# A change to a kernel

A Trainium2 kernel in Tile. Each change is traced through the code before it is run; then its result is given, and at the end why.

## The inputs

From the reference program:

~~~python
kernel_name = 'mk_prb_d1_jaxref_r4_bec8d0'
~~~

The reference program's inputs, by name, type and shape:

~~~text
L0_attn_x: float32 [4, 2048, 256]
L0_attn_Wq: float32 [256, 1024]
L0_attn_Wk: float32 [256, 1024]
L0_attn_Wv: float32 [256, 512]
L0_attn_Wo: float32 [512, 256]
L0_attn_Wg: float32 [256, 8]
L0_attn_bg: float32 [8]
L0_attn_Wog: float32 [256, 512]
L0_ffn_gate_w: float32 [64, 256]
L0_ffn_gate_bias: float32 [64]
L0_ffn_w_gate: float32 [64, 256, 128]
L0_ffn_w_up: float32 [64, 256, 128]
L0_ffn_w_down: float32 [64, 128, 256]
~~~

## The kernel

This version passes the check below. Parts that the changes do not touch are left out, as marked.

~~~python
from contextlib import ExitStack
import concourse.bass as bass
import concourse.tile as tile
from concourse import mybir
from concourse.masks import make_identity
from concourse._compat import with_exitstack
F32 = mybir.dt.float32
F32R = mybir.dt.float32r
F16 = mybir.dt.float16
BF16 = mybir.dt.bfloat16
I32 = mybir.dt.int32
AF = mybir.ActivationFunctionType
ALU = mybir.AluOpType
AX = mybir.AxisListType
PSUM = bass.MemoryType.PSUM
DRAM = bass.MemoryType.DRAM
P = 128
NT = 8192
NTL = NT // 128
D = 256
SEQ = 2048
H, DK, DV = 8, 128, 64
E, CAP, I = 64, 256, 128
G, TG, K = 8, 4, 8
SCALE = 2.5
GATE_NORM = 16.0
EPS = 1e-5
RT = 4
RB = RT * P
NB = NT // RB
S = 256
NS = NT // S
NCK = S // P
XW = D + E
ROWS = NT + P
UMIN = -40.0
SMIN = 4.248354255291589e-18
LMIN = -104.0
BIG = 1e30
XFIT = 2.0 ** 10
QFIT = 2.0 ** -14
KFIT = 2.0 ** -11
VFIT = 2.0 ** -14
FULL = 1024.0
NONE = -3e4
GQ = 4
Q = P // GQ
DGROUPS = ((0, 1), (1, 1), (2, 2), (4, 4), (8, 4), (12, 4))
TOGETHER = ((17, 21), (21, 25), (25, 29), (29, 31))
STEPS = 12
NF = 4
AHEAD = 2
EXPERTS = 4.8
def bc(ap, axis, n):
    a = ap.unsqueeze(axis)
    shape = list(a.shape)
    shape[axis] = n
    return a.to_broadcast(shape)
@with_exitstack
def gla_moe_kernel(ctx: ExitStack, tc: tile.TileContext, x, Wq, Wk, Wv, Wo, Wg, bg, Wog,
# ... lines 61 to 64 left out
    const = ctx.enter_context(tc.tile_pool(name="const", bufs=1))
    wts = ctx.enter_context(tc.tile_pool(name="wts", bufs=1))
    dram = ctx.enter_context(tc.tile_pool(name="dram", bufs=1, space=DRAM))
    xw_d = dram.tile([ROWS, XW], F32, name="xw_d")
    cnt_d = dram.tile([(NTL + 1) * E, P], F16, name="cnt_d")
    xT_d = [dram.tile([P, RT, 2, 2, P], F16, name=f"xT_d{b}") for b in range(NB)]
    el_d = [dram.tile([n * H * RT, P], F32, name=f"el_d{b}") for b, n in DGROUPS]
    at_d = [dram.tile([(s1 - s0) * S, D], F32, name=f"at_d{s0}") for s0, s1 in TOGETHER]
    la_d = [dram.tile([GQ, n * RT * H, P], F32, name=f"la_d{b}") for b, n in DGROUPS]
    ident = const.tile([P, P], F32, name="ident")
    make_identity(nc, ident)
    identh = const.tile([P, P], F16, name="identh")
    nc.vector.tensor_copy(identh, ident)
    setup = ExitStack()
    tmpc = setup.enter_context(tc.tile_pool(name="tmpc", bufs=1))
    ones = tmpc.tile([P, P], F32, name="ones")
    nc.vector.memset(ones, 1.0)
    u_le = const.tile([P, P], F32, name="u_le")
    nc.gpsimd.affine_select(out=u_le, in_=ones, pattern=[[1, P]], compare_op=ALU.is_ge,
                            fill=0.0, base=0, channel_multiplier=-1)
    u_gt = const.tile([P, P], F32, name="u_gt")
    nc.gpsimd.affine_select(out=u_gt, in_=ones, pattern=[[-1, P]], compare_op=ALU.is_gt,
                            fill=0.0, base=0, channel_multiplier=1)
    w_end = const.tile([P, NB, RT, H], F32, name="w_end")
    nl = const.tile([P, NB, RT, H], F32, name="nl")
    idx = const.tile([P, E, 2], I32, name="idx")
    cex = const.tile([P, E], F32, name="cex")
    slot = const.tile([P, 2], F32, name="slot")
    srow = const.tile([P, CAP], F16, name="srow")
    dd_t = [const.tile([P, NF, P + 2], F16, name=f"dd{i}") for i in range(2)]
    later_ = const.tile([P, P], F32, name="later")
# ... lines 96 to 99 left out
    made = {}
    WQ, WK, WV, WOG, GATE, WG = range(6)
    sq = const.tile([P, 6], F32, name="sq")
    nc.vector.memset(sq, 0.0)
    fit = const.tile([P, 6], F32, name="fit")
    unfit = const.tile([P, 6], F32, name="unfit")
    undo = const.tile([P, 1], F32, name="undo")
    def squares(j, t):
        n = t.shape[1] * t.shape[2]
        junk = stg1.tile([P, n], BF16, tag="junk", name="junk")
        nc.scalar.activation(junk, t.rearrange("p c n -> p (c n)"), AF.Square, accum_out=sq[:, j:j + 1])
    def fit_scales(js, tot):
        n = js.stop - js.start
        n2 = stg1.tile([P, n], F32, tag="n2", name="n2")
        nc.vector.tensor_reduce(n2, tot, axis=AX.X, op=ALU.add)
        y = stg1.tile([P, n], I32, tag="y", name="y")
        nc.vector.tensor_scalar(y, n2.bitcast(I32), 24, None, ALU.logical_shift_right)
        nc.vector.tensor_scalar(fit[:, js].bitcast(I32), y, -2.0 ** 23, 204 * 2.0 ** 23, ALU.mult, ALU.add)
        nc.vector.tensor_scalar(unfit[:, js].bitcast(I32), y, 2.0 ** 23, 40 * 2.0 ** 23, ALU.mult, ALU.add)
    def fit_small(j0, j1):
        js = slice(j0, j1)
        tot = ps["pj"].tile([P, j1 - j0], F32, tag="pj", name="tot")
        for k, u in enumerate((u_le, u_gt)):
            nc.tensor.matmul(tot, lhsT=u, rhs=sq[:, js], start=(k == 0), stop=(k == 1))
        fit_scales(js, tot.unsqueeze(2))
    staged = [0]
    grams = {}
    def load_weight(name, j, w, n, pause=False):
        parts = []
        for i, c in enumerate(range(0, n, 512)):
            staged[0] += 1
            pool, tag = ((qk, "k"), (qk, "qt"), (ktp, "kt"))[staged[0] % 3]
            t = pool.tile([P, 2, 512], F32, tag=tag, name=f"{name}_f{i}")
            parts.append((slice(c, c + 512), t))
            def load(t=t, c=c):
                nc.sync.dma_start(out=t, in_=w.rearrange("(c p) n -> p c n", p=P)[:, :, c:c + 512])
            if not (pause and c):
                load()
        hl = tuple(wts.tile([P, 2, n], F16, name=f"{name}_{k}") for k in "hl")
        raw[name] = (j, parts) + hl
        return load
    def gram(name, half=None):
        j, parts = raw[name][:2]
        if half != 1:
            grams[name] = ps["pj"].tile([P, P], F32, tag="pj", name="gram")
        for i, (_, t) in enumerate(parts):
            if half in (None, i):
                for c in range(2):
                    for n in range(0, 512, P):
                        made["gram"] = nc.tensor.matmul(
                            grams[name], lhsT=t[:, c, n:n + P], rhs=t[:, c, n:n + P], start=(i + c + n == 0),
                            stop=(i + c == len(parts) and n == 512 - P)).ins
    def fit_weight(name):
        j = raw[name][0]
        s2 = stg1.tile([P, P], F32, tag="s2", name="s2")
        nc.vector.tensor_tensor(s2, grams[name], ident, ALU.mult)
        tot = ps["pj"].tile([P, P], F32, tag="pj", name="tot")
        for k, u in enumerate((u_le, u_gt)):
            made["tot"] = nc.tensor.matmul(tot, lhsT=u, rhs=s2, start=(k == 0), stop=(k == 1)).ins
        fit_scales(slice(j, j + 1), tot)
    def split(hi, lo, t, scale):
        return (nc.scalar.activation(hi, t, AF.Copy, scale=scale).ins,
                nc.vector.scalar_tensor_tensor(lo, in0=t, scalar=scale, in1=hi,
                                               op0=ALU.mult, op1=ALU.subtract).ins)
    def split_weight(name, half=None):
        j, parts, hi, lo = raw[name]
        for i, (cs_, t) in enumerate(parts):
            if half in (None, i):
                made["hi " + name], made["lo " + name] = split(hi[:, :, cs_], lo[:, :, cs_], t, fit[:, j:j + 1])
        if half != 1:
            wparts[name] = (hi, lo)
    def split_wo(t):
        nc.vector.tensor_tensor(undo, unfit[:, WQ:WQ + 1], unfit[:, WK:WK + 1], ALU.mult)
        nc.vector.tensor_tensor(undo, undo, unfit[:, WV:WV + 1], ALU.mult)
        nc.vector.tensor_scalar(undo, undo, 0.5 / (QFIT * KFIT * VFIT), None, ALU.mult)
        hi = wts.tile([P, 4, D], F32R, name="wo_h")
        lo = wts.tile([P, 4, D], F32R, name="wo_l")
        split(hi, lo, t, undo)
        wparts["wo"] = (hi, lo)
        yield True
    xsp = ctx.enter_context(tc.tile_pool(name="xsp", bufs=2))
    qk = ctx.enter_context(tc.tile_pool(name="qk", bufs=2))
    ktp = ctx.enter_context(tc.tile_pool(name="ktp", bufs=2))
    elp = ctx.enter_context(tc.tile_pool(name="elp", bufs=3))
    ogp = ctx.enter_context(tc.tile_pool(name="ogp", bufs=2))
    lap = ctx.enter_context(tc.tile_pool(name="lap", bufs=6))
    vp_ = ctx.enter_context(tc.tile_pool(name="vp", bufs=3))
    smp = ctx.enter_context(tc.tile_pool(name="smp", bufs=4))
    w2 = ctx.enter_context(tc.tile_pool(name="w2", bufs=2))
    w1 = ctx.enter_context(tc.tile_pool(name="w1", bufs=1))
    ps_at = ctx.enter_context(tc.tile_pool(name="ps_at", bufs=1, space=PSUM))
    ps = {}
    def share_banks(n):
        if ps:
            ps.pop("stack").close()
        ps["stack"] = ctx.enter_context(ExitStack())
        ps["pj"] = ps["stack"].enter_context(tc.tile_pool(name=f"ps_pj{n}", bufs=n, space=PSUM))
        ps["mo"] = ps["stack"].enter_context(tc.tile_pool(name=f"ps_mo{n}", bufs=6 - n, space=PSUM))
    share_banks(4)
    def product(out_, a, b, first=True, last=True):
        nc.tensor.matmul(out_, lhsT=a[0], rhs=b[0], start=first, stop=False)
        nc.tensor.matmul(out_, lhsT=a[0], rhs=b[1], start=False, stop=False)
        return nc.tensor.matmul(out_, lhsT=a[1], rhs=b[0], start=False, stop=last).ins
    routing = ExitStack()
    r2 = routing.enter_context(tc.tile_pool(name="r2", bufs=2))
    r3 = routing.enter_context(tc.tile_pool(name="r3", bufs=3))
    dk = routing.enter_context(tc.tile_pool(name="dk", bufs=1))
    t5 = routing.enter_context(tc.tile_pool(name="t5", bufs=4))
    r1 = routing.enter_context(tc.tile_pool(name="r1", bufs=1))
    stg = routing.enter_context(tc.tile_pool(name="stg", bufs=1))
    stg1 = routing.enter_context(tc.tile_pool(name="stg1", bufs=1))
    tq = r1.tile([P, GQ, P], F32, name="tq")
    for g in range(GQ):
        nc.vector.tensor_scalar(tq[:, g], u_le, u_le[:, g * Q:g * Q + 1], None, ALU.subtract)
    uq = r1.tile([P, P], F32, name="uq")
    nc.vector.tensor_tensor(uq.rearrange("p (g i) -> p g i", g=GQ), bc(u_le[:, 0:P:Q], 2, Q),
                            u_le.rearrange("p (g i) -> p g i", g=GQ), ALU.subtract)
    lad = r1.tile([P, RT, P], BF16, name="lad")
    nc.vector.memset(lad, 1.0)
    nc.vector.tensor_copy(lad[:, 0], u_le)
    sloti = r1.tile([P, 2], I32, name="sloti")
    nc.gpsimd.iota(sloti, pattern=[[P, 2]], base=0, channel_multiplier=1)
    nc.vector.tensor_copy(slot, sloti)
    srowi = r1.tile([P, CAP], I32, name="srowi")
# ... lines 224 to 230 left out
    zcnt = r1.tile([E, P], F16, name="zcnt")
    nc.vector.memset(zcnt, 0.0)
    lastc = r1.tile([E, NTL + 1], F16, name="lastc")
    nc.vector.memset(lastc[:, 0:1], 0.0)
    tri = r1.tile([P, G, G], F32, name="tri")
# ... lines 236 to 239 left out
    gwz = r1.tile([P, 2, 2, E + H], F16, name="gwz")
    gbias = r1.tile([P, E], F32, name="gbias")
    brow = r1.tile([P, H], F32, name="brow")
    zs = r1.tile([P, NB, RT, H], F32, name="zs")
    sg = r1.tile([P, NB, RT, H], F32, name="sg")
    batch = {}
    def load_x(b):
        rows = slice(b * RB, (b + 1) * RB)
        xt = r2.tile([P, RT, D], F32, name="xt")
        src = xf[rows, :].rearrange("(t p) d -> p t d", p=P)
        n = 2 if b == 0 else RT
        for t in range(0, RT, n):
            nc.sync.dma_start(out=xt[:, t:t + n], in_=src[:, t:t + n])
        batch[b] = {"xt": xt}
    def turn_tokens(x16, xT):
        for t in range(0, RT, 2):
            tp = ps["mo"].tile([P, 2, 2, 2, P], F16, tag="mo", name="tp")
            for t2 in range(2):
                for a in range(2):
                    for c in range(2):
                        nc.tensor.transpose(tp[:, t2, a, c, :], x16[:, t + t2, a, c * P:(c + 1) * P], identh)
            nc.vector.tensor_copy(xT[:, t:t + 2], tp)
    def front(b):
        rows = slice(b * RB, (b + 1) * RB)
        xt = batch[b].pop("xt")
        st = r2.tile([P, RT, 6], F32, name="st")
        mv = r2.tile([P, RT, 2], F32, name="mv")
        for t in range(RT):
            nc.vector.bn_stats(out=st[:, t, :], in_=xt[:, t, :])
        for t in range(RT):
            nc.vector.bn_aggr(out=mv[:, t, :], in_=st[:, t, :])
        va = r2.tile([P, RT], F32, name="va")
        nc.vector.tensor_scalar(va, mv[:, :, 1], EPS, XFIT ** -2, ALU.add, ALU.mult)
        yi = r2.tile([P, RT], I32, name="yi")
        nc.vector.tensor_scalar(yi, va.bitcast(I32), 1, None, ALU.logical_shift_right)
        rstd = r2.tile([P, RT], F32, name="rstd")
        nc.vector.tensor_scalar(rstd.bitcast(I32), yi, -1.0, float(0x5f3759df), ALU.mult, ALU.add)
        yield True
        nt = r2.tile([P, RT], F32, name="nt")
        nb = r2.tile([P, RT], F32, name="nb")
        x16 = r1.tile([P, RT, 2, D], F16, name="x16")
        flat = x16.rearrange("p t a d -> p t (a d)")
        xT = r2.tile([P, RT, 2, 2, P], F16, name="xT")
        if b < 2:
            for _ in range(3):
                nc.vector.tensor_tensor(nt, rstd, rstd, ALU.mult)
                nc.vector.scalar_tensor_tensor(nt, in0=nt, scalar=-0.5, in1=va, op0=ALU.mult, op1=ALU.mult)
                nc.vector.scalar_tensor_tensor(rstd, in0=nt, scalar=1.5, in1=rstd, op0=ALU.add, op1=ALU.mult)
            nc.vector.scalar_tensor_tensor(nb, in0=mv[:, :, 0], scalar=-1.0, in1=rstd,
                                           op0=ALU.mult, op1=ALU.mult)
        else:
            for _ in range(3):
                nc.gpsimd.tensor_tensor(nt, rstd, rstd, ALU.mult)
                nc.gpsimd.tensor_tensor(nt, nt, va, ALU.mult)
                nc.gpsimd.tensor_scalar(nt, nt, -0.5, 1.5, ALU.mult, ALU.add)
                nc.gpsimd.tensor_tensor(rstd, rstd, nt, ALU.mult)
            nc.gpsimd.tensor_tensor(nb, mv[:, :, 0], rstd, ALU.mult)
            nc.gpsimd.tensor_scalar(nb, nb, -1.0, None, ALU.mult)
        if b < 2:
            for t in range(RT):
                made["hi"] = nc.scalar.activation(x16[:, t, 0, :], xt[:, t, :], AF.Identity,
                                                  bias=nb[:, t:t + 1], scale=rstd[:, t:t + 1]).ins
                xn = t5.tile([P, D], F32, tag="t5", name="xn")
                with tc.issue_after(made["xn"]) if b == 0 and t == 2 else ExitStack():
                    nc.vector.tensor_scalar(xn, xt[:, t, :], rstd[:, t:t + 1], nb[:, t:t + 1], ALU.mult, ALU.add)
                made["xn"] = nc.vector.tensor_tensor(x16[:, t, 1, :], xn, x16[:, t, 0, :], ALU.subtract).ins
        else:
            yield True
            for t in range(RT):
                nc.scalar.activation(xt[:, t, :], xt[:, t, :], AF.Identity,
                                     bias=nb[:, t:t + 1], scale=rstd[:, t:t + 1])
            yield True
            nc.scalar.copy(x16[:, :, 0, :], xt)
            nc.gpsimd.tensor_tensor(x16[:, :, 1, :], xt, x16[:, :, 0, :], ALU.subtract)
        if b < 2:
            turn_tokens(x16, xT)
        made["xw"] = nc.sync.dma_start(out=xw_d[rows, 0:D].rearrange("(t p) d -> p t d", p=P),
                                       in_=flat.bitcast(F32)).ins
        yield True
        if b >= 2:
            turn_tokens(x16, xT)
            yield True
        stored = nc.sync.dma_start(out=xT_d[b], in_=xT)
        with tc.issue_after(stored.ins):
            nc.sync.dma_start(out=of[rows, :], in_=xf[rows, :])
        batch[b]["xT"] = xT
        if 0 < b < NB - 1:
            load_x(b + 1)
        for _ in range(5 if b > 2 else 1):
            yield True
        lg = ps["mo"].tile([P, RT, E + H], F32, tag="mo", name="lg")
        for t in range(RT):
            for c in range(2):
                made["lg"] = product(lg[:, t, :], (xT[:, t, 0, c, :], xT[:, t, 1, c, :]),
                                     (gwz[:, 0, c, :], gwz[:, 1, c, :]), c == 0, c == 1)
# ... lines 335 to 338 left out
        sc = r3.tile([P, RT, E], F32, name="sc")
        nc.scalar.activation(sc, lg[:, :, 0:E], AF.Sigmoid, scale=unfit[:, GATE:GATE + 1])
        batch[b]["sc"] = sc
        yield True
    def decays(gi):
        b0, nb_ = DGROUPS[gi]
        n = nb_ * H * RT
        z = zs[:, b0:b0 + nb_].rearrange("p b t h -> p (b t h)")
        sm = sg[:, b0:b0 + nb_].rearrange("p b t h -> p (b t h)")
        nc.vector.tensor_scalar(sm, sm, SMIN, None, ALU.max)
        made["ln"] = nc.scalar.activation(sm, sm, AF.Ln).ins
        nc.vector.tensor_scalar(z, z, -UMIN, 0.0, ALU.add, ALU.min)
        nc.vector.tensor_scalar(z, z, LMIN - UMIN, None, ALU.max)
        yield True
        nc.vector.tensor_tensor(z, z, sm, ALU.add)
        yield True
        cs = ps["mo"].tile([P, 3, n], F32, tag="mo", name="cs")
        for k, u in enumerate((u_gt, u_le, uq)):
            made["cs"] = nc.tensor.matmul(cs[:, k, :], lhsT=u, rhs=z, start=True, stop=True).ins
        le = dk.tile([P, n], F32, tag="le", name="le")
        nc.scalar.activation(le, cs[:, 1], AF.Exp)
        made["exp"] = nc.scalar.activation(w_end[:, b0:b0 + nb_].rearrange("p b t h -> p (b t h)"),
                                           cs[:, 0], AF.Exp).ins
        made["lt2"] = nc.vector.tensor_copy(nl[:, b0:b0 + nb_].rearrange("p b t h -> p (b t h)"), cs[:, 2]).ins
        yield True
        ep = ps["mo"].tile([n, P], F32, tag="mo", name="ep")
        nc.tensor.transpose(ep, le, ident)
        els = dk.tile([n, P], F32, tag="ls", name="els")
        nc.vector.tensor_copy(els, ep)
        nc.sync.dma_start(out=el_d[gi], in_=els)
        lp = ps["mo"].tile([n, GQ, P], F32, tag="mo", name="lap")
        made["ltp"] = nc.tensor.matmul(lp.rearrange("n g i -> n (g i)"), lhsT=z,
                                       rhs=tq.rearrange("p g i -> p (g i)"), start=True, stop=True).ins
        las = dk.tile([n, GQ, P], F32, tag="las", name="las")
        made["lts"] = nc.vector.tensor_copy(las, lp).ins
        made["lt"] = nc.sync.dma_start(out=la_d[gi].rearrange("g n i -> n g i"), in_=las).ins
        yield True
    def back(b):
        rows = slice(b * RB, (b + 1) * RB)
        sc = batch[b]["sc"]
        sfc = r1.tile([P, RT * G, G], F32, name="sfc")
        nc.gpsimd.tensor_tensor(sfc.rearrange("p (t g) k -> p t (g k)", t=RT), sc,
                                bc(gbias, 1, RT), ALU.add)
        h1 = r1.tile([P, RT * G, 4], F32, name="h1")
        l1 = r1.tile([P, RT * G, 4], F32, name="l1")
        nc.vector.tensor_tensor(h1, sfc[:, :, 0:4], sfc[:, :, 4:8], ALU.max)
        nc.vector.tensor_tensor(l1, sfc[:, :, 0:4], sfc[:, :, 4:8], ALU.min)
        hi, lo = h1, l1
        for n in (2, 1):
            h2 = r1.tile([P, RT * G, n], F32, name=f"h2_{n}")
            m2 = r1.tile([P, RT * G, n], F32, name=f"m2_{n}")
            l2 = r1.tile([P, RT * G, n], F32, name=f"l2_{n}")
            nc.vector.tensor_tensor(h2, hi[:, :, 0:n], hi[:, :, n:2 * n], ALU.max)
            nc.vector.tensor_tensor(l2, lo[:, :, 0:n], lo[:, :, n:2 * n], ALU.max)
            nc.vector.tensor_tensor(m2, hi[:, :, 0:n], hi[:, :, n:2 * n], ALU.min)
            nc.vector.tensor_tensor(l2, l2, m2, ALU.max)
            hi, lo = h2, l2
        gs = r1.tile([P, RT, G], F32, name="gs")
        nc.vector.tensor_tensor(gs.rearrange("p t g -> p (t g)"), hi[:, :, 0], lo[:, :, 0], ALU.add)
        yield True
        ga = bc(gs, 2, G)
        gb = bc(gs, 3, G)
        cg = t5.tile([P, RT, G, G], F32, tag="t5", name="cg")
        ce = t5.tile([P, RT, G, G], F32, tag="t5", name="ce")
        nc.vector.tensor_tensor(cg, ga, gb, ALU.is_gt)
        nc.vector.tensor_tensor(ce, ga, gb, ALU.is_equal)
        nc.gpsimd.tensor_tensor(ce, ce, bc(tri, 1, RT), ALU.mult)
        nc.gpsimd.tensor_tensor(cg, cg, ce, ALU.add)
        rank = r1.tile([P, RT * G], F32, name="rank")
        nc.vector.tensor_reduce(rank, cg.rearrange("p t a b -> p (t a) b"), AX.X, ALU.add)
        gm = r1.tile([P, RT * G], F32, name="gm")
        nc.vector.tensor_scalar(gm, rank, TG - 0.5, None, ALU.is_lt)
        pen = r1.tile([P, RT * G], F32, name="pen")
        nc.vector.tensor_scalar(pen, gm, BIG, -BIG, ALU.mult, ALU.add)
        tmp = t5.tile([P, RT * G, G], F32, tag="t5", name="tmp")
        nc.gpsimd.tensor_tensor(tmp, sfc, bc(gm, 2, G), ALU.mult)
        nc.gpsimd.tensor_tensor(tmp, tmp, bc(pen, 2, G), ALU.add)
        yield True
        tmf = tmp.rearrange("p (t g) k -> p t (g k)", t=RT)
        m8 = r1.tile([P, RT, 8], F32, name="m8")
        rep = t5.tile([P, RT, E], F32, tag="t5", name="rep")
        for t in range(RT):
            nc.vector.max(out=m8[:, t, :], in_=tmf[:, t, :])
        for t in range(RT):
            nc.vector.match_replace(out=rep[:, t, :], in_to_replace=m8[:, t, :],
                                    in_values=tmf[:, t, :], imm_value=-3e38)
        sel = r2.tile([P, RT, E], BF16, name="sel")
        nc.vector.tensor_tensor(sel, tmf, rep, ALU.not_equal)
        yield True
        cp = ps["mo"].tile([E, RT, P], F32, tag="mo", name="cp")
        for t in range(RT):
# ... lines 430 to 432 left out
        seen = r2.tile([E, 1], F32, name="seen")
        cr = r2.tile([E, RT, P], F16, name="cr")
        if b == 0:
            nc.vector.tensor_copy(seen, cp[:, RT - 1, P - 1:P])
            nc.vector.tensor_scalar(cr, cp, FULL, None, ALU.min)
        else:
            nc.vector.tensor_scalar(seen, cp[:, RT - 1, P - 1:P], batch["seen"], None, ALU.add)
            nc.vector.tensor_scalar(cr, cp, batch["seen"], FULL, ALU.add, ALU.min)
        batch["seen"] = seen
        nc.gpsimd.tensor_copy(lastc[:, 1 + b * RT:1 + (b + 1) * RT], cr[:, :, P - 1])
        nc.sync.dma_start(
            out=cnt_d[(1 + b * RT) * E:(1 + (b + 1) * RT) * E, :].rearrange("(t e) i -> e t i", e=E), in_=cr)
        yield True
        ws = t5.tile([P, RT, E], F32, tag="t5", name="ws")
        nc.gpsimd.tensor_tensor(ws, sc, sel, ALU.mult)
        wsum = r1.tile([P, RT], F32, name="wsum")
        nc.vector.tensor_reduce(wsum, ws, AX.X, ALU.add)
        nc.vector.tensor_scalar(wsum, wsum, 1e-20, XFIT ** 2 / (SCALE * 0.5), ALU.add, ALU.mult)
        wr = r1.tile([P, RT], F32, name="wr")
        nc.vector.reciprocal(wr, wsum)
        nc.gpsimd.tensor_tensor(ws, ws, bc(wr, 2, E), ALU.mult)
        nc.sync.dma_start(out=xw_d[rows, D:XW].rearrange("(t p) e -> p t e", p=P), in_=ws)
        yield True
        del batch[b]
        yield True
    def lists():
        lct = ps["mo"].tile([NTL, E], F16, tag="mo", name="lct")
        nc.tensor.transpose(lct, lastc[:, 0:NTL], identh[0:E, 0:E])
        nc.vector.tensor_copy(cex[0:NTL], lct)
        yield True
    moe = {}
    def in_turn(issue):
        with tc.issue_after(moe["turn"]) if "turn" in moe else ExitStack():
            moe["turn"] = issue().ins
        return moe["turn"]
    def steps(g):
        both = []
        for t in range(2):
            c = moe["m1"].tile([NTL, NF, P], F16, name=f"c{t}")
            nc.sync.dma_start(out=c, in_=cnt_d[t * E:(t + NTL) * E, :].rearrange(
                "(t e) i -> t e i", e=E)[:, g * NF:(g + 1) * NF, :])
            both.append(c)
        nc.vector.tensor_tensor(dd_t[g % 2][0:NTL, :, 0:P], both[1], both[0], ALU.subtract)
    def find(e):
        m2 = moe["m2"]
        before = m2.tile([P, CAP], F16, name="before")
        nc.vector.tensor_scalar(before, srow, cex[:, e:e + 1], None, ALU.is_ge)
        row = ps["mo"].tile([P, 2, P + 1], F32, tag="mo", name="row")
# ... lines 481 to 483 left out
        le_ = m2.tile([P, 2, P], F16, name="le_")
        place = m2.tile([P, 2], F32, name="place")
# ... lines 486 to 489 left out
    def look(e):
        if e < E:
            if e % NF == 0:
                steps(e // NF)
            find(e)
    def fetch(e):
        xe = moe["w4"].tile([P, 2, XW], F32, name="xe", bufs=5)
        for f in range(2):
            in_turn(lambda: nc.gpsimd.indirect_dma_start(
                out=xe[:, f, :], out_offset=None, in_=xw_d[:, :],
                in_offset=bass.IndirectOffsetOnAxis(ap=idx[:, e, f:f + 1], axis=0)))
        return dict(xe=xe)
    def expert_weights(e, m):
        w = moe["w4"].tile([P, 6, I], F32, name="w", bufs=3)
        nc.sync.dma_start(out=w[:, 0:2], in_=w_gate[e].rearrange("(c p) i -> p c i", p=P))
        nc.sync.dma_start(out=w[:, 2:4], in_=w_up[e].rearrange("(c p) i -> p c i", p=P))
        made["w"] = nc.sync.dma_start(out=w[:, 4:6].rearrange("p c i -> p (c i)"), in_=w_down[e]).ins
        m["w"] = w
    def expert_in(e, m):
        xt = ps["mo"].tile([P, 2, 2, 2, P], F16, tag="mo", name="xet")
# ... lines 510 to 516 left out
        wh = w3.tile([P, 6, I], F32R, name="wh")
        wl = w3.tile([P, 6, I], F32R, name="wl")
        nc.scalar.copy(wh, m["w"])
        x2 = m1.tile([P, 2, 2, 2, P], F32R, name="xe2")
# ... lines 521 to 523 left out
    def expert_mid(e, m):
        wh, wl, xh, xl = m["wh"], m["wl"], m["xh"], m["xl"]
        gu = ps["mo"].tile([P, 2, CAP], F32, tag="mo", name="gu")
# ... lines 527 to 530 left out
        hs = moe["m1"].tile([P, CAP], F32, name="hs")
# ... lines 532 to 536 left out
    def expert_split(e, m):
        hh = moe["m2"].tile([P, CAP], F32R, name="hh")
        hl = moe["m2"].tile([P, CAP], F32R, name="hl")
        nc.scalar.copy(hh, m["hs"])
        moe["late"].append((nc.vector, hl, m["hs"], hh))
        m["h"] = (hh, hl)
    def expert_out(e, m):
        wh, wl = (m[k][:, 4:6].rearrange("p c i -> p (c i)") for k in ("wh", "wl"))
        hh, hl = m["h"]
        yp = ps["mo"].tile([P, 2, D], F32, tag="mo", name="yp")
        for f in range(2):
            fs = slice(f * P, (f + 1) * P)
            product(yp[:, f, :], (hh[:, fs], hl[:, fs]), (wh, wl))
        y = moe["m2"].tile([P, 2, D], F32, name="y", bufs=4)
        for f in range(2):
            nc.scalar.activation(y[:, f, :], yp[:, f, :], AF.Copy, scale=m["xe"][:, f, D + e:D + e + 1])
        m["y"] = y
    adds = []
    def behind_adds(ins):
        for a in adds[-2:]:
            tc.add_manual_dep(ins, a.name, mybir.DependencyInfo(
                mybir.DependencyClass.Sync, mybir.DependencyReason.DATA), reason="adds")
    def expert_add(e, m):
        two = [in_turn(lambda: nc.gpsimd.indirect_dma_start(
            out=of, out_offset=bass.IndirectOffsetOnAxis(ap=idx[:, e, f:f + 1], axis=0),
            in_=m["y"][:, f, :], in_offset=None, compute_op=ALU.add,
            bounds_check=NT - 1, oob_is_err=False)) for f in range(2)]
        for ins in two:
            behind_adds(ins)
        tc.declare_no_dep(two[1], two[0], reason="the halves of an expert share no row")
        adds.extend(two)
    expert_stages = [expert_weights, expert_in, expert_mid, expert_out, expert_add]
    def expert_late():
        for eng, lo, full, hi in moe["late"]:
            eng.tensor_tensor(lo, full, hi, ALU.subtract)
        moe["late"] = []
    def expert_step(new):
# ... lines 574 to 576 left out
        if new and moe["next"] < E:
            e = moe["next"]
            moe["at"].append([e, fetch(e), 0])
            moe["next"] += 1
            look(e + AHEAD + 1)
        mids = []
        for it in q:
# ... lines 584 to 587 left out
            if st == 2:
                mids.append((e, m))
            it[2] += 1
        for e, m in mids:
            expert_split(e, m)
        moe["at"] = [it for it in moe["at"] if it[2] < len(expert_stages)]
    side = []
    clock = [0]
    owed = [0.4]
    anchor = []
    def step():
        now = clock[0]
        clock[0] += 1
        with ExitStack() as es:
            if len(anchor) > 1:
                es.enter_context(tc.issue_after(anchor[-2]))
            for it in list(side):
                if it[0] <= now and next(it[1], None) is None:
                    side.remove(it)
        if "at" in moe:
            owed[0] += EXPERTS / STEPS
            new = owed[0] >= 1.0
            if new:
                owed[0] -= 1.0
            expert_late()
            if new or moe["next"] >= E:
                expert_step(new)
    blk = {}
    def begin_block(s):
        blk[s] = dict(el=[None, None], wall=[None, None], q=[None, None], k=[None, None], kt=[None, None],
                      v=[None] * NCK, vw=[None] * NCK, oT=[None] * NCK)
        blk[s]["aux"] = nc.gpsimd if s < NB else nc.vector
        b, c0 = s // 2, (s % 2) * NCK
        if s == 0:
            xs = batch[0]["xT"][:, 0:NCK]
        else:
            xs = xsp.tile([P, NCK, 2, 2, P], F16, name="xs")
            nc.sync.dma_start(out=xs, in_=xT_d[b][:, c0:c0 + NCK])
        blk[s]["x"] = xs[:, :, 0], xs[:, :, 1]
    def load_la(s, half, ck):
        b, c = s // 2, (s % 2) * NCK + ck
        la = lap.tile([P, 4, P], F32, name="la")
        gi = max(i for i, g in enumerate(DGROUPS) if g[0] <= b)
        r = ((b - DGROUPS[gi][0]) * RT + c) * H + half * 4
        src = la_d[gi][:, r:r + 4, :].rearrange("g h i -> g (h i)")
        for g in range(GQ):
            blk[s]["loaded"] = nc.sync.dma_start(out=la[g * Q:(g + 1) * Q].rearrange("p h i -> p (h i)"),
                                                 in_=src[g].partition_broadcast(Q))
        blk[s]["la", half, ck] = la
    def load_el(s, half):
        b, c0 = s // 2, (s % 2) * NCK
        el = elp.tile([P, NCK, 4, P], F32, name="el")
        gi = max(i for i, g in enumerate(DGROUPS) if g[0] <= b)
        r0 = ((b - DGROUPS[gi][0]) * RT + c0) * H
        src = el_d[gi][r0:r0 + NCK * H, :].rearrange("(c h) i -> c (h i)", h=H)[:, half * 4 * P:(half + 1) * 4 * P]
        made["el"] = nc.sync.dma_start(out=el.rearrange("p c h t -> p c (h t)"), in_=src.partition_broadcast(P)).ins
        blk[s]["el"][half] = el
    def project(s, name, col0, n):
        wh, wl = wparts[name]
        xh, xl = blk[s]["x"]
        pj = ps["pj"].tile([P, NCK, 2, P], F32, tag="pj", name="pj")
        for i in range(2):
            cs_ = slice(col0 + i * n, col0 + (i + 1) * n)
            for c in range(2):
                made["pj"] = product(pj[:, :, i, :], (wh[:, c, cs_], wl[:, c, cs_]), (xh[:, :, c, :], xl[:, :, c, :]),
                                     c == 0, c == 1)
        return pj.rearrange("p c h t -> p c (h t)")
    def two_heads(t, i):
        return t[:, :, 2 * i:2 * i + 2, :].rearrange("p c h t -> p c (h t)")
    def gate(s, i):
        if i == 0:
            blk[s]["og"] = ogp.tile([P, NCK, 4, P], F32, name="og")
        pj = project(s, "wog", i * 2 * P, P)
        nc.scalar.activation(two_heads(blk[s]["og"], i), pj, AF.Tanh, scale=og_fit)
    def values(s, ck):
        B = blk[s]
        b, c0 = s // 2, (s % 2) * NCK
        xh, xl = B["x"]
        vp = ps["pj"].tile([P, H, DV], F32, tag="pj", name="pj")
        for c in range(2):
            product(vp.rearrange("p h v -> p (h v)"), (xh[:, ck, c, :], xl[:, ck, c, :]),
                    (wparts["wv"][0][:, c, :], wparts["wv"][1][:, c, :]), c == 0, c == 1)
        v = vp_.tile([P, H, DV], F32, name="v")
        nc.scalar.activation(v, vp, AF.Copy, scale=VFIT)
        B["v"][ck] = v
        if (s * NCK + ck + 1) % (SEQ // P):
            vwh = vp_.tile([P, H, DV], F16, name="vwh")
            vwl = vp_.tile([P, H, DV], F16, name="vwl")
            vw = w1.tile([P, H, DV], F32, name="vw")
            B["aux"].tensor_tensor(vw, v, bc(w_end[:, b, c0 + ck, :], 2, DV), ALU.mult)
            nc.scalar.copy(vwh, vw)
            B["aux"].tensor_tensor(vwl, vw, vwh, ALU.subtract)
            B["vw"][ck] = (vwh, vwl)
    def queries(s, half, i):
        B = blk[s]
        if i == 0:
            B["q"][half] = tuple(qk.tile([P, NCK, 4, P], dt, name=n)
# ... lines 685 to 691 left out
        if i == 1:
            wall = smp.tile([P, NCK, 4], F32, name="wall")
            with tc.issue_after(read.ins):
                B["aux"].tensor_copy(wall, el[:, :, :, P - 1])
            B["wall"][half] = wall
    def keys(s, half, i):
        B = blk[s]
        if i == 0:
            B["k"][half] = qk.tile([P, NCK, 2, 4, P], F16, name="k")
        k = B["k"][half]
        pj = project(s, "wk", (half * 4 + 2 * i) * DK, DK)
        split(two_heads(k[:, :, 0], i), two_heads(k[:, :, 1], i), pj, DK ** -0.5 * KFIT)
    def turn_keys(s, half, ck):
        B = blk[s]
        k = B["k"][half][:, ck].rearrange("p a h t -> p (a h) t")
        kp = ps["pj"].tile([P, 2 * 4, P], F16, tag="pj", name="kp")
        for i in range(2 * 4):
            nc.tensor.transpose(kp[:, i, :], k[:, i, :], identh)
        if ck == 0:
            B["kt"][half] = ktp.tile([P, NCK * 2 * 4, P], F16, name="kt")
        kt = B["kt"][half][:, ck * 8:ck * 8 + 8]
        if "at" in moe:
            nc.scalar.copy(kt, kp)
        else:
            nc.scalar.copy(kt[:, 0:4], kp[:, 0:4])
            nc.vector.tensor_copy(kt[:, 4:8], kp[:, 4:8])
    def unit_l(s, half, ck):
        B = blk[s]
        b, c = s // 2, (s % 2) * NCK + ck
        dc = B["la", half, ck]
        if "at" in moe:
            nc.vector.tensor_tensor(dc, dc, bc(later_, 1, 4), ALU.min)
        else:
            nc.gpsimd.affine_select(out=dc, in_=dc, pattern=[[0, 4], [1, P]], compare_op=ALU.is_ge,
                                    fill=NONE, base=0, channel_multiplier=-1)
        for i in range(4):
            hh = half * 4 + i
            nc.scalar.activation(dc[:, i], dc[:, i], AF.Exp, bias=nl[:, b, c, hh:hh + 1])
        B["dc", half, ck] = dc
    def unit_a(s, half, ck):
        B = blk[s]
        qh, ql, _ = B["q"][half]
        k = B["k"][half]
        if (s, half, ck) == (NS - 1, 1, 1):
            sp = ps["mo"].tile([P, 4, P], F32, tag="mo", name="sp")
        else:
            sp = ps_at.tile([P, 4, P], F32, name="sp", bufs=1)
        for i in range(4):
            product(sp[:, i, :], (k[:, ck, 0, i, :], k[:, ck, 1, i, :]), (qh[:, ck, i, :], ql[:, ck, i, :]))
        B["sp"] = sp
    def unit_m(s, half, ck):
        B = blk[s]
        dc = B["dc", half, ck]
        anchor.append(nc.vector.tensor_tensor(dc, B["sp"], dc, ALU.mult).ins)
    state = [None, None]
    def outputs(units):
        od = ps_at.tile([P, 2, 2, P], F32, name="od", bufs=1)
        begun = ExitStack()
        for n, (s, half, ck) in reversed(list(enumerate(units))):
            B = blk[s]
            first = (s * NCK + ck) % (SEQ // P) == 0
            h0 = half * 4
            v, dc, qt = B["v"][ck], B["dc", half, ck], B["q"][half][2]
            for j in range(2):
                for i in range(2):
                    mm = nc.tensor.matmul(od[i * DV:(i + 1) * DV, n, j, :], lhsT=v[:, h0 + 2 * j + i, :],
                                          rhs=dc[:, 2 * j + i, :], start=True, stop=first)
                    if i == j == 0:
                        begun.enter_context(tc.issue_after(mm.ins))
                if not first:
                    for i in range(2):
                        mm = nc.tensor.matmul(od[i * DV:(i + 1) * DV, n, j, :], lhsT=state[half][:, 2 * j + i, :],
                                              rhs=qt[:, ck, 2 * j + i, :], start=False, stop=True)
        begun.close()
        made["od"] = mm.ins
        for n, (s, half, ck) in enumerate(units):
            B = blk[s]
            if half == 0:
                B["oT"][ck] = vp_.tile([P, 4, P], F32, name="oT")
# ... lines 771 to 773 left out
    def states(units):
        units = [u for u in units if (u[0] * NCK + u[2] + 1) % (SEQ // P)]
        if not units:
            return
        dp = ps["pj"].tile([P, 2, 4, DV], F32, tag="pj", name="dp")
        for n, (s, half, ck) in enumerate(units):
            kt, vw = blk[s]["kt"][half][:, ck * 8:ck * 8 + 8], blk[s]["vw"][ck]
            with tc.issue_after(made["od"]):
                for i in range(4):
                    product(dp[:, n, i, :], (kt[:, i, :], kt[:, 4 + i, :]),
                            tuple(t[:, half * 4 + i, :] for t in vw))
        for n, (s, half, ck) in enumerate(units):
            B = blk[s]
            new = w2.tile([P, 4, DV], F32, tag=f"state{half}", name=f"state{half}")
            if (s * NCK + ck) % (SEQ // P) == 0:
                nc.vector.tensor_copy(new, dp[:, n])
            else:
                B["aux"].tensor_tensor(new, state[half], bc(B["wall"][half][:, ck, :], 2, DV), ALU.mult)
                nc.vector.tensor_tensor(new, new, dp[:, n], ALU.add)
            state[half] = new
    def split_o(s, ck):
        B = blk[s]
        oh_ = w2.tile([P, 4, P], F32R, name="oh")
        ol_ = w2.tile([P, 4, P], F32R, name="ol")
        nc.scalar.copy(oh_, B["oT"][ck])
        B["aux"].tensor_tensor(ol_, B["oT"][ck], oh_, ALU.subtract)
        B["oT"][ck] = (oh_, ol_)
    def output(s, ck):
        B = blk[s]
        if ck == 0:
            B["res"] = w2.tile([P, NCK, D], F32, name="res")
        oh_, ol_ = B["oT"][ck]
        rp = ps["pj"].tile([P, D], F32, tag="pj", name="pj")
        for hp in range(4):
            product(rp, (oh_[:, hp, :], ol_[:, hp, :]),
                    (wparts["wo"][0][:, hp, :], wparts["wo"][1][:, hp, :]), hp == 0, hp == 3)
        nc.scalar.copy(B["res"][:, ck, :], rp)
    def finish(s):
        res = blk[s]["res"]
        rows = slice(s * S, (s + 1) * S)
        if s < TOGETHER[0][0]:
            nc.gpsimd.dma_start(out=of[rows, :].rearrange("(t p) d -> p t d", p=P), in_=res, accum_op=ALU.add)
        elif s < NS - 1:
            i = max(i for i, g in enumerate(TOGETHER) if g[0] <= s)
            s0, s1 = TOGETHER[i]
            nc.scalar.dma_start(out=at_d[i][(s - s0) * S:(s - s0 + 1) * S, :].rearrange("(t p) d -> p t d", p=P),
                                in_=res)
            if s + 1 == s1:
                def add():
                    return nc.gpsimd.dma_start(out=of[s0 * S:s1 * S, :], in_=at_d[i], accum_op=ALU.add,
                                                max_dma_last_dim=8 * D * 4)
                behind_adds(in_turn(add))
        else:
            mo = xsp.tile([P, NCK, D], F32, tag="xs", name="mo")
            dst = of[rows, :].rearrange("(t p) d -> p t d", p=P)
            with tc.issue_after(made["el"]), tc.issue_after(made["w"]):
                behind_adds(nc.sync.dma_start(out=mo, in_=dst).ins)
            for t in range(NCK):
                nc.vector.tensor_tensor(mo[:, t], mo[:, t], res[:, t], ALU.add)
                behind_adds(nc.sync.dma_start(out=dst[:, t], in_=mo[:, t]).ins)
        del blk[s]
    done = []
    def block(s):
        n = s + 1 < NS
        states(done)
        if s:
            split_o(s - 1, 1)
        if n:
            begin_block(s + 1)
            load_la(s, 1, 1)
            load_la(s + 1, 0, 0)
            load_el(s + 1, 0)
        unit_l(s, 0, 1)
        keys(s, 1, 0)
        step()
        unit_a(s, 0, 1)
        keys(s, 1, 1)
# ... lines 851 to 870 left out
        done[:] = (s, 0, 1), (s, 1, 0)
        outputs(done)
        step()
        states(done)
        split_o(s, 0)
        if not n:
            load_la(s, 1, 1)
            unit_l(s, 1, 1)
            unit_a(s, 1, 1)
            output(s, 0)
            unit_m(s, 1, 1)
            outputs([(s, 1, 1)])
            split_o(s, 1)
            step()
            return
        load_la(s + 1, 0, 1)
        load_la(s + 1, 1, 0)
        load_el(s + 1, 1)
        unit_l(s, 1, 1)
        keys(s + 1, 0, 0)
        step()
        unit_a(s, 1, 1)
        keys(s + 1, 0, 1)
# ... lines 894 to 910 left out
        step()
    load_x(0)
    gw = stg.tile([P, 2, E], F32, name="gate_f")
    nc.sync.dma_start(out=gw, in_=gate_wT.rearrange("(c p) e -> p c e", p=P))
    wg = stg.tile([P, 2, H], F32, name="wg_f")
    nc.sync.dma_start(out=wg, in_=Wg.rearrange("(c p) h -> p c h", p=P))
    nc.sync.dma_start(out=brow, in_=bg.partition_broadcast(P))
    load_weight("wog", WOG, Wog, H * DV)
    load_weight("wv", WV, Wv, H * DV)
    load_weight("wq", WQ, Wq, H * DK)
    later = load_weight("wk", WK, Wk, H * DK, True)
    squares(GATE, gw)
    nc.vector.tensor_scalar(wg, wg, 1.0 / GATE_NORM, None, ALU.mult)
# ... lines 924 to 927 left out
    for _ in range(3):
        next(f0)
    zrow = stg1.tile([P, XW], F32, name="zrow")
    nc.vector.memset(zrow, 0.0)
    with tc.issue_after(made["xw"]):
        later()
        nc.sync.dma_start(out=xw_d[NT:ROWS, :], in_=zrow)
        nc.sync.dma_start(out=cnt_d[0:E, :], in_=zcnt)
        load_x(1)
    fit_small(WOG, WG + 1)
    gram("wv")
    gram("wq")
    gram("wk", 0)
    after = tc.issue_after
    with after(made["hi"]), after(made["xn"]):
        for j, t, cs_ in ((GATE, gw, slice(0, E)), (WG, wg, slice(E, E + H))):
            split(gwz[:, 0, :, cs_], gwz[:, 1, :, cs_], t, fit[:, j:j + 1])
        split_weight("wog")
    og_fit = const.tile([P, 1], F32, name="og_fit")
    with after(made["xn"]):
        nc.vector.tensor_scalar(og_fit, unfit[:, WOG:WOG + 1], 0.5, None, ALU.mult)
        fit_weight("wv")
    with after(made["lo wog"]), after(made["hi wog"]):
        split_weight("wv")
    with after(made["tot"]):
        for _ in f0:
            pass
    d0 = decays(0)
    next(d0)
    begin_block(0)
    with after(made["lg"]), after(made["ln"]):
        gate(0, 0)
        gate(0, 1)
    with after(made["lg"]):
        gram("wk", 1)
        next(d0)
        fit_weight("wq")
    with after(made["tot"]), after(made["ln"]):
        split_weight("wq", 0)
    with after(made["pj"]), after(made["hi wq"]):
        next(d0)
        fit_weight("wk")
    with after(made["cs"]), after(made["exp"]):
        values(0, 0)
    for _ in d0:
        pass
    with after(made["lt"]):
        load_el(0, 0)
    with after(made["el"]):
        load_la(0, 0, 0)
    with after(blk[0]["loaded"].ins):
        load_el(0, 1)
        load_la(0, 0, 1)
        load_la(0, 1, 0)
        nc.sync.dma_start(out=gbias, in_=gate_bias.partition_broadcast(P))
    with after(made["cs"]), after(made["exp"]):
        queries(0, 0, 0)
    with after(made["exp"]), after(made["lts"]):
        split_weight("wk", 0)
    with after(made["ltp"]):
        queries(0, 0, 1)
        keys(0, 0, 0)
        keys(0, 0, 1)
    with after(made["lo wk"]), after(made["hi wk"]):
        split_weight("wq", 1)
        split_weight("wk", 1)
    values(0, 1)
    wo_f = ogp.tile([P, 4, D], F32, tag="og", name="wo_f")
    with after(blk[0]["loaded"].ins):
        nc.sync.dma_start(out=wo_f, in_=Wo.rearrange("(c p) n -> p c n", p=P))
    side.append((2, split_wo(wo_f)))
    def start_front(b):
        return 0 if b < 2 else 6 if b == 2 else (b - 2) * STEPS
    for b in range(NB):
        if b:
            f = front(b)
            side.append((start_front(b), f))
            if b == 1:
                with after(made["lt2"]):
                    next(f)
        side.append((b * STEPS + (6 if b else 0), back(b)))
        for i, (b0, nb_) in enumerate(DGROUPS):
            if i and b0 + nb_ - 1 == b:
                side.append((start_front(b) + (11 if b > 2 else 6), decays(i)))
    unit_l(0, 0, 0)
    unit_a(0, 0, 0)
    turn_keys(0, 0, 0)
    turn_keys(0, 0, 1)
    step()
    unit_m(0, 0, 0)
    done.append((0, 0, 0))
    outputs(done)
    for s in range(NS):
        if not side and "at" not in moe:
# ... lines 1022 to 1025 left out
            moe["w4"] = ctx.enter_context(tc.tile_pool(name="w4", bufs=2))
            moe["w3"] = ctx.enter_context(tc.tile_pool(name="w3", bufs=3))
            moe["m2"] = ctx.enter_context(tc.tile_pool(name="m2", bufs=2))
            moe["m1"] = ctx.enter_context(tc.tile_pool(name="m1", bufs=1))
# ... lines 1030 to 1032 left out
        block(s)
    output(NS - 1, 1)
    finish(NS - 1)
_INS = ["L0_attn_x", "L0_attn_Wq", "L0_attn_Wk", "L0_attn_Wv", "L0_attn_Wo", "L0_attn_Wg", "L0_attn_bg",
        "L0_attn_Wog", "L0_ffn_gate_w", "L0_ffn_gate_bias", "L0_ffn_w_gate", "L0_ffn_w_up",
        "L0_ffn_w_down"]
def kernel(**inputs):
# ... lines 1040 to 1046 left out
    for name in _INS:
# ... lines 1048 to 1052 left out
        args.append(nc.dram_tensor(f"in_{name}_dram", a.shape, _mybir.dt.from_np(a.dtype),
                                   kind="ExternalInput").ap())
    o = nc.dram_tensor("out_0_dram", (NT // SEQ, SEQ, D), F32, kind="ExternalOutput").ap()
    with _tile.TileContext(nc, schedule_with_timeline_sim=True) as tc:
        gla_moe_kernel(tc, *args, o)
    r = _run(nc, [arrays], core_ids=[0])
    return r.results[0]["out_0_dram"]
~~~

## The check

Each version is built for the chip and then run in the instruction-level simulator with its race detector on. The run must end, and the outputs must be finite and agree with the reference within bounds. A version can fail by a data race, a semaphore race, a deadlock, NaN or inf, wrong values, a read of memory that it has not written, or a refusal by the build. The simulator fills memory that was never written with NaN and refuses most reads of bytes that still belong to an earlier tile. Tile gives a tile its slot at its first write; tiles of one tag take their slots in the order in which the code first writes them, while other ready work may be reordered; a deadlock over slots is found when the kernel is built. The race detector takes semaphore waits and drains, with what follows from them, as order. Queue order serves between TensorE's matmuls and transposes, except in the row-tile case below; on another engine it does not order a compute instruction's write after an earlier compute instruction's read, whatever the distance. It also counts as data races, when nothing orders them, two engines on one PSUM bank and 32-partition quadrant, reads included; two matmuls from different row tiles of one tiling mode into one bank and quadrant; and two Pool instructions in which different Q7 cores both read or both write the same 16 partitions, the cores being counted from each operand's start partition. A wait on an engine's compute instruction covers its earlier compute instructions. Most reads of SBUF or PSUM bytes last written under another tensor's name are refused, padding included.

## Change 1, to the kernel above

~~~diff
--- before.py
+++ after.py
@@ -304,13 +304,17 @@
                     nc.vector.tensor_scalar(xn, xt[:, t, :], rstd[:, t:t + 1], nb[:, t:t + 1], ALU.mult, ALU.add)
                 made["xn"] = nc.vector.tensor_tensor(x16[:, t, 1, :], xn, x16[:, t, 0, :], ALU.subtract).ins
         else:
-            yield True
-            for t in range(RT):
-                nc.scalar.activation(xt[:, t, :], xt[:, t, :], AF.Identity,
-                                     bias=nb[:, t:t + 1], scale=rstd[:, t:t + 1])
-            yield True
-            nc.scalar.copy(x16[:, :, 0, :], xt)
-            nc.gpsimd.tensor_tensor(x16[:, :, 1, :], xt, x16[:, :, 0, :], ALU.subtract)
+            if b < NB - 1:
+                load_x(b + 1)
+            for t in range(RT + 1):
+                yield True
+                if t < RT:
+                    nc.scalar.activation(xt[:, t, :], xt[:, t, :], AF.Identity,
+                                         bias=nb[:, t:t + 1], scale=rstd[:, t:t + 1])
+                if t in (2, 4):
+                    ts = slice(t - 2, t)
+                    nc.scalar.copy(x16[:, ts, 0, :], xt[:, ts])
+                    nc.gpsimd.tensor_tensor(x16[:, ts, 1, :], xt[:, ts], x16[:, ts, 0, :], ALU.subtract)
         if b < 2:
             turn_tokens(x16, xT)
         made["xw"] = nc.sync.dma_start(out=xw_d[rows, 0:D].rearrange("(t p) d -> p t d", p=P),
@@ -323,9 +327,9 @@
         with tc.issue_after(stored.ins):
             nc.sync.dma_start(out=of[rows, :], in_=xf[rows, :])
         batch[b]["xT"] = xT
-        if 0 < b < NB - 1:
-            load_x(b + 1)
-        for _ in range(5 if b > 2 else 1):
+        if b == 1:
+            load_x(2)
+        for _ in range(2 if b > 2 else 1):
             yield True
         lg = ps["mo"].tile([P, RT, E + H], F32, tag="mo", name="lg")
         for t in range(RT):
@@ -385,6 +389,8 @@
         nc.vector.tensor_tensor(l1, sfc[:, :, 0:4], sfc[:, :, 4:8], ALU.min)
         hi, lo = h1, l1
         for n in (2, 1):
+            if n == 1:
+                yield True
             h2 = r1.tile([P, RT * G, n], F32, name=f"h2_{n}")
             m2 = r1.tile([P, RT * G, n], F32, name=f"m2_{n}")
             l2 = r1.tile([P, RT * G, n], F32, name=f"l2_{n}")
@@ -419,6 +425,7 @@
         rep = t5.tile([P, RT, E], F32, tag="t5", name="rep")
         for t in range(RT):
             nc.vector.max(out=m8[:, t, :], in_=tmf[:, t, :])
+        yield True
         for t in range(RT):
             nc.vector.match_replace(out=rep[:, t, :], in_to_replace=m8[:, t, :],
                                     in_values=tmf[:, t, :], imm_value=-3e38)
@@ -624,6 +631,7 @@
             xs = xsp.tile([P, NCK, 2, 2, P], F16, name="xs")
             nc.sync.dma_start(out=xs, in_=xT_d[b][:, c0:c0 + NCK])
         blk[s]["x"] = xs[:, :, 0], xs[:, :, 1]
+    sums = {}
     def load_la(s, half, ck):
         b, c = s // 2, (s % 2) * NCK + ck
         la = lap.tile([P, 4, P], F32, name="la")
@@ -631,9 +639,9 @@
         r = ((b - DGROUPS[gi][0]) * RT + c) * H + half * 4
         src = la_d[gi][:, r:r + 4, :].rearrange("g h i -> g (h i)")
         for g in range(GQ):
-            blk[s]["loaded"] = nc.sync.dma_start(out=la[g * Q:(g + 1) * Q].rearrange("p h i -> p (h i)"),
-                                                 in_=src[g].partition_broadcast(Q))
-        blk[s]["la", half, ck] = la
+            made["la"] = nc.sync.dma_start(out=la[g * Q:(g + 1) * Q].rearrange("p h i -> p (h i)"),
+                                                 in_=src[g].partition_broadcast(Q)).ins
+        sums[s, half, ck] = la
     def load_el(s, half):
         b, c0 = s // 2, (s % 2) * NCK
         el = elp.tile([P, NCK, 4, P], F32, name="el")
@@ -718,7 +726,7 @@
     def unit_l(s, half, ck):
         B = blk[s]
         b, c = s // 2, (s % 2) * NCK + ck
-        dc = B["la", half, ck]
+        dc = sums.pop((s, half, ck))
         if "at" in moe:
             nc.vector.tensor_tensor(dc, dc, bc(later_, 1, 4), ALU.min)
         else:
@@ -840,8 +848,11 @@
             split_o(s - 1, 1)
         if n:
             begin_block(s + 1)
-            load_la(s, 1, 1)
-            load_la(s + 1, 0, 0)
+            if s == 0:
+                load_la(s, 1, 1)
+                load_la(s + 1, 0, 0)
+            load_la(s + 1, 0, 1)
+            load_la(s + 1, 1, 0)
             load_el(s + 1, 0)
         unit_l(s, 0, 1)
         keys(s, 1, 0)
@@ -874,7 +885,6 @@
         states(done)
         split_o(s, 0)
         if not n:
-            load_la(s, 1, 1)
             unit_l(s, 1, 1)
             unit_a(s, 1, 1)
             output(s, 0)
@@ -883,8 +893,9 @@
             split_o(s, 1)
             step()
             return
-        load_la(s + 1, 0, 1)
-        load_la(s + 1, 1, 0)
+        load_la(s + 1, 1, 1)
+        if s + 2 < NS:
+            load_la(s + 2, 0, 0)
         load_el(s + 1, 1)
         unit_l(s, 1, 1)
         keys(s + 1, 0, 0)
@@ -975,7 +986,7 @@
         load_el(0, 0)
     with after(made["el"]):
         load_la(0, 0, 0)
-    with after(blk[0]["loaded"].ins):
+    with after(made["la"]):
         load_el(0, 1)
         load_la(0, 0, 1)
         load_la(0, 1, 0)
@@ -993,7 +1004,7 @@
         split_weight("wk", 1)
     values(0, 1)
     wo_f = ogp.tile([P, 4, D], F32, tag="og", name="wo_f")
-    with after(blk[0]["loaded"].ins):
+    with after(made["la"]):
         nc.sync.dma_start(out=wo_f, in_=Wo.rearrange("(c p) n -> p c n", p=P))
     side.append((2, split_wo(wo_f)))
     def start_front(b):
@@ -1005,7 +1016,7 @@
             if b == 1:
                 with after(made["lt2"]):
                     next(f)
-        side.append((b * STEPS + (6 if b else 0), back(b)))
+        side.append((b * STEPS + (3 if b else 0), back(b)))
         for i, (b0, nb_) in enumerate(DGROUPS):
             if i and b0 + nb_ - 1 == b:
                 side.append((start_front(b) + (11 if b > 2 else 6), decays(i)))
~~~

### Trace

1. Hunks in order.
 - `front`, b >= 2: `load_x(b + 1)` moves up ahead of the normalising; the RT activations, copies to `x16` and Pool subtracts spread over RT + 1 steps (`xt` r2, `x16` r1).
 - `front`: the later `load_x` stays for b == 1 only; wait yields go from 5 to 2.
 - `back`: one yield inside the (2, 1) loop, one between `max` and `match_replace` (r1 tiles, tag `t5`).
 - `sums` replaces `blk[s]["la", ...]`; `made["la"]` replaces `blk[s]["loaded"]`.
 - `block`: la loads come half a block earlier (`lap`, 6 slots; DRAM `la_d`).
 - Prologue: `made["la"]` as anchor. `back` starts at 12b + 3 instead of 12b + 6 for b >= 1.

2. `front` loop. `for t in range(RT + 1)` yields first, then handles `t < RT`. Trips: t=0, 1, 2 activate rows 0, 1, 2; at t=2 `ts` = 0:2 is copied, both rows being done; t=3 activates row 3; t=4 copies 2:4. All of `x16` is written before the `xw_d` DMA. The Pool operands are all SBUF, so they are legal. Row coverage is complete.

3. Does `front` still reach `lg` before its users? Offsets for b > 2: stats 0, Newton 1, activations 2 to 5, last copy and DMA 6, turn 7, store 8, second yield 9, `lg` 10. The old count was 0, 1, 2, 3, 4, five yields from 5 to 9, then 10. These are equal, and `decays` starts at +11. For b = 2 the start is 6, with a single yield: `lg` at step 15 against 12 before; `decays(2)` starts at 12 + 11 = 23. `back(2)` starts at 27. Both come later than 15.

4. `xt` slots. Two exist. `load_x(4)` is issued at step 13 from `front(3)`; it takes the slot of `xt(2)`, whose last read is at step 12 (6 + 6). The last reader precedes it in the code, and Tile adds the wait. Also `x16` (one slot): `front(3)` writes it first at step 16, while `front(2)` reads it in `turn_tokens` at step 13. `batch[b + 1]` exists before `front(b + 1)` pops it: b = 2 loads 3 at step 7, popped at 12. For b = 15 the guard `b < NB - 1` stops the load.

5. `back` has two more yields: for b >= 1 segments at 12b + 3 to 12b + 10, 12 apart, and for b = 0 at 0 to 7, so successive `back`s do not overlap on r1 tiles. For b >= 1 `ws` is at 12b + 9 (12b + 10 before), so `sc` is not held longer; for b = 0 it is at 6 (4 before); `sc(b + 3)` is written at 12b + 22, later. Tag `t5` keeps its first-write order cg, ce, tmp, rep, ws in four slots; `ws` finds a free slot, since cg's and ce's are free after the `rank` reduce. `back(1)` runs from 15, after `sc` of `front(1)` at step 2.

6. `lap` occupancy. Prologue: (0,0,0), (0,0,1), (0,1,0). Block 0 start adds (0,1,1), (1,0,0), (1,0,1), (1,1,0), which is seven in all; (0,0,0) was last read by `outputs(done)` ahead of the loop, so the seventh has a slot. Mid-block adds (1,1,1) and (2,0,0) after `outputs(done)` consumed (0,0,1) and (0,1,0). Steady state: (s,0,1), (s,1,0), (s,1,1), (s+1,0,0) plus two new ones, exactly 6. At s = 30 the start loads (31,0,1), (31,1,0), and mid loads (31,1,1); s + 2 = 32 is refused by the guard; block 31 loads none and pops all. Slots balance, provided the left-out end of `block` consumes (s,1,1) and (s+1,0,0).

7. Names: `sums.pop((s, half, ck))` finds each key once. `made["la"]` is an `.ins`; both readers pass it to `after` directly, with the last load being (0,0,0) and then (0,1,0), as before.

8. Is `la_d[gi]` written before each earlier load? The writer is in `decays`: its fourth segment holds `nc.sync.dma_start(out=la_d[gi]...)`, so it comes three steps after the start. Starts: `decays(1)` (b = 1) at `start_front(1) + 6` = 6, written at clock 9. `decays(2)` at 23, written at 26. `decays(3)` at 60 + 11 = 71, written at 74.

9. Clock of the loads. One `step()` runs before the loop (clock 0). Steps per block are partly left out, but constants agree on 12: old `back(15)` runs 186 to 192, and block 16, the first whose `aux` is not Pool, starts at 193 = 16·12 + 1. The offsets of 6 in `side` fit a half-block.

10. Middle trips: `load_la(4,0,0)` sits in mid block 2, around clock 30, after 26. `load_la(8,0,0)` sits in mid block 6, around 78, after 74. Later groups have more room. These are ordered by Tile's DRAM dependency.

11. First trip: in block 0 the new line `load_la(s + 2, 0, 0)` is `load_la(2, 0, 0)`: b = 1, `gi` = 1, rows `la_d[1][:, 0:4]`. It is traced after the `step()` following `outputs(done)`. With six steps in the first half, clocks 1 to 6 have run, so `decays(1)` has done only its first segment (the Ln). Its write at clock 9 is still three steps ahead in the code. Formerly this load stood at block 1's start, clock 13, behind the write. `lists` or any other printed code never writes `la_d[1]`.

12. Could the first half hold nine steps? Two are printed; 20 lines (851 to 870) are left out, and must also hold half 1's queries, `unit_l`, `unit_a`, two `unit_m` and `turn_keys`. With 12 per block, nine in the first half would leave three for a second half of equal work. This seems unlikely, though it is not shown.

13. Consequence: Tile derives dependencies from code order, so a read traced before the write gets no RAW edge; the later write gets a WAR edge behind it. The DMA therefore reads DRAM that was never written, on every schedule.

14. Weighing: `front`, `back`, `lap` slots and renames close. The one fault is the first-trip load of `la_d[1]` ahead of its writer. A refused read of unwritten memory comes before any NaN reaches the output. The remaining doubt is the left-out step count. The forecast is a read of memory never written.

Verdict before the run: it reads memory that it has not written, or goes out of bounds (chance of passing: 24 in 100).

### Result

The version produced NaN or inf.

~~~text
NonfiniteError: la_d1_92 has 16384 nan elements, 100%
~~~

## Trying a fix

Step 11 found it: block 0's `load_la(2, 0, 0)` precedes the `la_d[1]` write. The message's `la_d1` is that tensor; 16384 is one quarter's broadcast, 32 partitions × 4 heads × 128. A repair must trace this load after `decays(1)`; block 1's start is the former place.

~~~diff
--- before.py
+++ after.py
@@ -851,4 +851,5 @@
             if s == 0:
                 load_la(s, 1, 1)
+            if s < 2:
                 load_la(s + 1, 0, 0)
             load_la(s + 1, 0, 1)
@@ -895,5 +896,5 @@
             return
         load_la(s + 1, 1, 1)
-        if s + 2 < NS:
+        if 0 < s < NS - 2:
             load_la(s + 2, 0, 0)
         load_el(s + 1, 1)
~~~

Block 1's start follows clock 9, so the load gets its edge behind the write. Keys (1,0,0) to (31,0,0) are still each loaded once, and the `lap` tiles keep their order with one fewer held across the first boundary. Later groups are written at 26, 74, 122 and 170, ahead of their loads at the likely twelve steps a block. What remains is a fault in the `front` or `back` spreading that the NaN hid. Chance of passing: 86 in 100.

The patched version passed the check.

The pass confirms that the load of (2, 0, 0) was the fault. The patch cures it and gives up the half-block lead for that one load; it was not run on a chip. Correction: "16384 is one quarter's broadcast" is not shown, since all of `la_d[1]`, 4 · 32 · 128, also makes 16384. For block 1's start and the later groups the try rested on the steps of `block`, some of which are left out; no other printed place needs mending.

## Why change 1 failed

Tile orders accesses by the order of the code, so a read traced before its writer gets no dependency on it. The kernel before the change issued this load at the start of block 1, behind the write. A chip would be harmed: the DMA would fetch whatever DRAM held as log decays (not run).

The trace in hindsight. Step 11 decided it.

The result is a `NonfiniteError`. The verdict's "reads memory that it has not written" names the right event but not the message.

Steps 9, 11 and 12 rested on left-out steps of `block`: six in the first half was a guess. The result, with the pass after moving this one load, settles that the load preceded step 9 of the clock. Step 10's later groups hold in the patched version, which keeps those loads and passes.

To carry over. When a prefetch is moved earlier in a software pipeline, check its first trips, and the first trip on each new source, against the step at which that source is written in code order; Tile gives a read traced before its writer no wait on that writer.
